# A change to a kernel

A Trainium2 kernel in raw Bass. Each change is traced through the code before it is run; then its result is given, and at the end why.

## The inputs

From the reference program:

~~~python
kernel_name = 'mk_gnn_preln_d4_gnn_r8_8dee88'
~~~

The reference program's inputs, by name, type and shape:

~~~text
x: float32 [12500, 128]
src: int32 [200000]
dst: int32 [200000]
edge_attr_128: float32 [200000, 128]
edge_weight: float32 [200000]
L0_gnn_u: float32 [1, 16]
L0_gnn_W1: float32 [272, 1024]
L0_gnn_b1: float32 [1024]
L0_gnn_W2: float32 [1024, 128]
L0_gnn_b2: float32 [128]
L1_gnn_w: float32 [128, 128]
L1_gnn_w_r: float32 [128, 128]
L1_gnn_att_w: float32 [384]
L1_gnn_loop_w: float32 [128, 128]
L2_gnn_W_src: float32 [128, 128]
L2_gnn_b_src: float32 [128]
L2_gnn_W_dst: float32 [128, 128]
L2_gnn_b_dst: float32 [128]
L3_gnn_batch_ptr: int32 [9]
L3_gnn_W_rel: float32 [128, 128]
L3_gnn_b_rel: float32 [128]
L3_gnn_W_root: float32 [128, 128]
L3_gnn_gamma: float32 [128]
L3_gnn_beta: float32 [128]
~~~

## The kernel

This version passes the check below. Parts that the changes do not touch are left out, as marked.

~~~python
import concourse.bass as bass
from concourse import mybir
from contextlib import ExitStack
F32 = mybir.dt.float32
I32 = mybir.dt.int32
U32 = mybir.dt.uint32
BF16 = mybir.dt.bfloat16
ALU = mybir.AluOpType
ACT = mybir.ActivationFunctionType
AX = mybir.AxisListType.X
D = 128
BE = 512
# ... lines 13 to 15 left out
CT = 13
CE = CT * 128
# ... lines 18 to 20 left out
def gnn(nc, x, src, dst, ea, ew, u, W1, b1, W2, b2, w, w_r, att, loop_w, Ws, bs, Wd, bd_,
        Wrel, brel, Wroot, gamma, beta, out):
    NN, NE = x.shape[0], src.shape[0]
    NBF = (NE - 4 * TP) // BE
    NR = NBF + 1
    NW = (NN + 127) // 128
# ... lines 27 to 33 left out
    NCK = (NE + CE - 1) // CE
# ... lines 35 to 37 left out
    NPC = 4 * NCK
    NITQ = (((NE + 3 * NCK * NW) // 4 + 127 * NW + 127) // 128 + UN - 1) // UN
    NBQ = NITQ * UN
    assert CE + 3 * 98 <= 4 * BE and NCK <= 128 and NITQ <= 128 and NBP >= 24 and NITQ >= 3
    def dram(name, shape, dt=F32):
        return nc.dram_tensor(name, shape, dt, kind="Internal").ap()
# ... lines 44 to 57 left out
    NC = max(NN + 132, 12632)
    AREA = sb("AREA", [128, 3 * NC])
# ... lines 60 to 65 left out
    GS = sb("GS", [128, UN, 4, TW])
    XR = sb("XR", [128, max(UN * BE, 4 * NPC, 5 * NBQ, 2 * NR * 4)])
    RNG = sb("RNG", [128, max(2 * NR, 8 * NCK, 2 * NBQ) + 2], I32)
    ID = sb("ID", [128, 128])
    IDB = sb("IDB", [128, 128], BF16)
    ONE = sb("ONE", [128, 128])
    ONB = sb("ONB", [128, 128], BF16)
    IO = sb("IO", [128, 128])
    IOB = sb("IOB", [128, 128], BF16)
# ... lines 75 to 78 left out
    GF = GS[:].rearrange("p s r f -> p (s r f)")
    PS = top.enter_context(nc.psum_tensor("PS", [128, 8, 512], F32))
# ... lines 81 to 84 left out
    class Phase:
# ... lines 86 to 90 left out
        def sem(self, name):
            if name not in self.s:
                nsem[0] += 1
                self.s[name] = nc.alloc_semaphore(name=f"{name}_{nsem[0]}")
            return self.s[name]
        def on(self, eng):
            def add(f):
                self.q[eng].append(f)
                return f
            return add
        def tile(self, shape, dt=F32, name="w"):
            self.nt += 1
            nsem[0] += 1
            return self.ctx.enter_context(nc.sbuf_tensor(f"{name}{nsem[0]}", shape, dt))
        def run(self):
# ... lines 106 to 114 left out
            nc.clear_and_free_semaphores(list(self.s.values()))
            nc.all_engine_barrier()
    def chain(e, sem):
        n = [0]
        def link(ins):
            n[0] += 1
            ins.then_inc(sem, 1)
            e.wait_ge(sem, n[0])
        return link
# ... lines 124 to 127 left out
    def p_const():
# ... lines 129 to 132 left out
        def _(e):
            link = chain(e, z)
            e.iota(IO[:], [[1, 128]], base=0, channel_multiplier=0, allow_small_or_imprecise_dtypes=True)
            e.iota(IP[:], [[0, 1]], base=0, channel_multiplier=1, allow_small_or_imprecise_dtypes=True)
            e.memset(ONE[:], 1.0)
            link(e.memset(ID[:], 0.0))
            link(e.affine_select(out=ID[:], in_=ID[:], compare_op=ALU.not_equal, fill=1.0, base=0,
                                 pattern=[[-1, 128]], channel_multiplier=1))
        @p.on("sync")
        def _(e):
            e.wait_ge(zr, 1)
            k = 0
            for t in (t2d, t3d, t4d):
                for o in range(NN, NX, 128):
                    m = min(128, NX - o)
                    e.dma_start(t[o:o + m, :], ZT[0:m, :]).then_inc(zr, 16)
                    k += 1
            e.wait_ge(zr, 1 + 16 * k)
        @p.on("vector")
        def _(e):
            e.memset(ZT[:], 0.0).then_inc(zr, 1)
            e.memset(DIN[:], 0.0)
            e.memset(DOUT[:], 0.0)
            e.memset(RNG[:], 0)
            e.wait_ge(z, 2)
            e.tensor_copy(IDB[:], ID[:])
            e.tensor_copy(ONB[:], ONE[:])
            e.tensor_copy(IOB[:], IO[:]).then_inc(c, 1)
            e.wait_ge(c, 1)
        p.run()
    def turn_rows(p, ready, pairs):
        tr, cp = p.sem("tr"), p.sem("cp")
        jobs = [(f, t, ci, r) for f, t in pairs for ci in range(NCH) for r in range(4)]
        @p.on("tensor")
        def _(e):
            e.wait_ge(*ready)
            for k, (f, t, ci, r) in enumerate(jobs):
                n = chunks[ci][1]
                if k >= 8:
                    e.wait_ge(cp, k - 7)
                v = f[0:n, ci, :].rearrange("b (p r) -> b r p", r=4)[:, r, :]
                e.transpose(PS[:, k % 8, 0:n], v, ID[0:n, 0:n]).then_inc(tr, 1)
        @p.on("vector")
        def _(e):
            for k, (f, t, ci, r) in enumerate(jobs):
                c0, n = chunks[ci]
                e.wait_ge(tr, k + 1)
                o = t.rearrange("p (b r) -> p b r", r=4)[:, c0:c0 + n, r]
                e.tensor_copy(o, PS[:, k % 8, 0:n]).then_inc(cp, 1)
            e.wait_ge(cp, len(jobs))
    def load_list(p, keys, full):
# ... lines 184 to 188 left out
        ld, st, dv, rs = (p.sem(n) for n in ("ld", "st", "dv", "rs"))
        nld = [0]
        @p.on("sync")
        def _(e):
            def put(o, i):
                e.dma_start(o, i).then_inc(ld, 16)
# ... lines 195 to 205 left out
        def _(e):
            e.wait_ge(ld, 16 * nld[0])
# ... lines 208 to 223 left out
        def _(e):
            e.wait_ge(dv, 3)
            for ci, (c0, n) in enumerate(chunks):
                e.dma_start(rngd[c0:c0 + n, :], rg[0:n, ci, :]).then_inc(st, 16)
            e.wait_ge(st, 16 * NCH)
            e.dma_start(RNG[0:1, 0:2 * NR], rngd.rearrange("(o r) t -> o (r t)", o=1)).then_inc(rs, 16)
            e.wait_ge(rs, 16)
        turn_rows(p, (dv, 3), [(fl[2], keys)] + [(fl[i], t) for i, t in full])
    B0 = AREA[:, NC:2 * NC]
    _o = [0]
    def take(n, dt=F32):
        v = B0[:, _o[0]:_o[0] + n]
        _o[0] += n
        return v if dt == F32 else v.bitcast(dt)
    MP = take(5 * NPC)
    SI = take(NPC, I32)
    V3 = take(128)
    HTS = take(1056)
# ... lines 242 to 248 stand in the diff
    YT = AREA[:, 2 * NC + 5300:3 * NC]
    assert _o[0] <= NC
    X0 = AREA[:, 0:NC]
    def p_lists():
        p = Phase()
        SF = AB[:, 0, NR * 4:NR * 8]
        load_list(p, KLD, [(1, SF)])
        @p.on("vector")
        def _(e):
            e.tensor_copy(IDX, SF).then_inc(p.sem("ix"), 1)
            e.wait_ge(p.sem("ix"), 1)
        p.run()
    def p_cells():
        p = Phase()
# ... lines 263 to 280 stand in the diff
            def put(o, i):
                e.dma_start(o, i).then_inc(ld, 16)
                nld[0] += 1
            for t, d in ((SI_, src), (DI_, dst), (EWC, ew)):
                if n > 1:
                    put(t[0:n - 1, :], d[0:(n - 1) * CE].rearrange("(c k) -> c k", k=CE))
                put(t[n - 1:n, 0:NL], d[(n - 1) * CE:NE].rearrange("(c k) -> c k", c=1))
            for o in range(NL, CE, NL):
                m = min(NL, CE - o)
                put(DI_[n - 1:n, o:o + m], dst[(n - 1) * CE:(n - 1) * CE + m].rearrange("(c k) -> c k", c=1))
            if NL < CE:
                e.wait_ge(pz, 2)
                put(SI_[n - 1:n, NL:CE], PADI[:, 0:CE - NL])
# ... lines 294 to 300 stand in the diff
            e.wait_ge(st, 32)
        @p.on("gpsimd")
# ... lines 303 to 313 stand in the diff
            for a, v in ((0, COP), (3, EWE)):
                for i in range(3):
                    if k:
                        e.wait_ge(wp, k)
                    e.tensor_copy(fv[:, :, a + i], v).then_inc(wp, 1)
                    k += 1
                    if i < 2:
                        e.wait_ge(wp, k)
                        e.tensor_tensor(v, v, fv[:, :, a + i], ALU.subtract).then_inc(wp, 1)
                        k += 1
            e.wait_ge(wp, k)
        @p.on("vector")
        def _(e):
            link = chain(e, dv)
            e.wait_ge(ld, 16 * nld[0])
            link(e.tensor_copy(DF[0:n], DI_[0:n]))
# ... lines 330 to 336 stand in the diff
            link(e.tensor_scalar(DF[0:n], DF[0:n], mn[0:n, 0:1], None, ALU.subtract))
# ... lines 338 to 366 stand in the diff
            link(e.tensor_tensor_scan(TBI[:], ONS[:], TB[:], 0.0, ALU.mult, ALU.add))
            link(e.tensor_tensor(TB[:], TBI[:], TB[:], ALU.subtract))
            link(e.scalar_tensor_tensor(out=DQ[0:n], in0=TB[0:n], scalar=128.0, in1=PRE[0:n], op0=ALU.mult, op1=ALU.add))
            link(e.tensor_tensor(DQ[0:n], DQ[0:n], LBG[0:n], ALU.subtract))
            e.tensor_copy(DD[0:n, 0:1], DQ[0:n, 0:1])
            link(e.tensor_tensor(DD[0:n, 1:98], DQ[0:n, 1:98], DQ[0:n, 0:97], ALU.subtract))
            e.nop().then_inc(mm, 1)
            e.wait_ge(mm, 4)
            e.tensor_copy(LBT[0:98, :], PS[0:98, 4, 0:n])
            e.tensor_copy(TBT[0:98], PS[0:98, 6, 0:1])
            link(e.tensor_copy(DT[0:98], PS[0:98, 5, 0:n]))
            d3 = DD3.rearrange("p (k t) -> p t k", t=3) if (3 * NCK) % 2 == 0 else DD3[:, 0:3 * NCK].rearrange("p (k t) -> p t k", t=3)
# ... lines 379 to 381 left out
            link(e.tensor_tensor(DR[1][0:98], DR[0][0:98], d3[0:98, 1, :], ALU.subtract))
            e.tensor_copy(d3[0:98, 2, :], DR[1][0:98])
            link(e.tensor_scalar(WG[0:98], IOX[0:98], TBT[0:98, 0:1], None, ALU.is_ge))
            e.nop().then_inc(mm, 1)
            e.wait_ge(mm, 6)
            for q in range(0, NBQ, 512):
                m = min(512, NBQ - q)
                i = e.tensor_scalar(IOX[:, q:q + m], PS[:, 6 + q // 512, 0:m], float(NW - 1), None, ALU.min)
            link(i)
            o = RNG[64:65, 0:2 * NBQ].rearrange("o (b t) -> o b t", t=2)
            e.tensor_scalar(o[:, :, 0], IOX[64:65, :], 128.0, None, ALU.mult)
            e.tensor_scalar(o[:, :, 1], IOX[64:65, :], 128.0, 1.0, ALU.mult, ALU.add)
# ... lines 394 to 412 stand in the diff
            e.transpose(PS[0:98, 4, 0:n], LBG[0:n], ID[0:n, 0:n])
            e.transpose(PS[0:98, 5, 0:n], DD[0:n], ID[0:n, 0:n])
            e.transpose(PS[0:98, 6, 0:128], TBI[:], ID[:]).then_inc(mm, 1)
            e.wait_ge(mm, 5)
            for q in range(0, NBQ, 512):
# ... lines 418 to 495 stand in the diff
    def p_perm():
        p = Phase()
        n = NCK
        y0 = NPC + 4
        PIH = [YT[:, y0 + 832 * i:y0 + 832 * i + 832].bitcast(BF16).rearrange("p (t k) -> p t k", k=128) for i in range(3)]
        y0 += 3 * 832
        OHG = [YT[:, y0 + 256 * i:y0 + 256 * i + 256].bitcast(BF16) for i in range(2)]
        y0 += 512
        OH6 = [YT[:, y0 + 104 * i:y0 + 104 * i + 104].bitcast(BF16).rearrange("p (t k) -> p t k", k=16) for i in range(3)]
        y0 += 312
        PAY = [YT[:, y0 + 624 * i:y0 + 624 * i + 624].bitcast(BF16).rearrange("p (t k f) -> p t k f", k=16, f=6)
               for i in range(3)]
        IOG = YT[:, y0 + 1872:y0 + 2384]
        h6, py, ph, og, mp, mg, ev, io, eg = (p.sem(k) for k in ("h6", "py", "ph", "og", "mp", "mg", "ev", "io", "eg"))
        @p.on("gpsimd")
        def _(e):
            e.iota(IOG, [[1, 512]], base=0, channel_multiplier=0, allow_small_or_imprecise_dtypes=True).then_inc(io, 1)
            fv = FLD.rearrange("p (c t f) -> p c t f", t=CT, f=6)
            for c in range(n):
                e.wait_ge(h6, c + 1)
                if c >= 3:
                    e.wait_ge(mp, c - 2)
                e.tensor_tensor(PAY[c % 3], OH6[c % 3].unsqueeze(3).to_broadcast([128, CT, 16, 6]),
                                fv[:, c, :, :].unsqueeze(2).to_broadcast([128, CT, 16, 6]), ALU.mult).then_inc(py, 1)
        @p.on("vector")
        def _(e):
            e.wait_ge(io, 1)
            lv = LP.rearrange("p (c t) -> p c t", t=CT)
            for c in range(n):
                if c >= 3:
                    e.wait_ge(py, c - 2)
                e.tensor_tensor(OH6[c % 3], IOB[:, 0:16].unsqueeze(1).to_broadcast([128, CT, 16]),
# ... lines 528 to 537 stand in the diff
            for q in range(0, n, 42):
                m = min(42, n - q)
                e.wait_ge(mg, q + m)
                e.tensor_reduce(GQR[:, 4 * q:4 * q + 4 * m], PS[:, 4 + q // 42, 0:12 * m].rearrange("p (k t) -> p k t", t=3),
                                AX, ALU.add).then_inc(eg, 1)
            e.wait_ge(eg, (n + 41) // 42)
        @p.on("tensor")
        def _(e):
            for c in range(n):
                e.wait_ge(ph, c + 1)
                e.wait_ge(py, c + 1)
                if c >= 4:
                    e.wait_ge(ev, c - 3)
# ... lines 551 to 561 left out
        def _(e):
            for c in range(n):
                e.wait_ge(mp, c + 1)
                e.activation(PRAW[:, 96 * c:96 * c + 96], PS[:, c % 4, 0:96], ACT.Copy).then_inc(ev, 1)
            e.wait_ge(ev, n)
        p.run()
    def p_post():
# ... lines 569 to 581 left out
        GL, PRI, VM, GF_, T1, T2 = (XR[:, NPC * i:NPC * i + NPC] for i in range(6))
        GI, TI, TJ = (GF[:, NPC * i:NPC * i + NPC].bitcast(I32) for i in range(3))
        g, dv, st, tp, cp, pf, ac = (p.sem(k) for k in ("g", "dv", "st", "tp", "cp", "pf", "ac"))
        mv = MP.rearrange("p (b t) -> p b t", t=5)
        @p.on("gpsimd")
        def _(e):
            v = PF.rearrange("p (b t) -> p b t", t=5)
            e.memset(v[:, :, 0:4], 255.0).then_inc(pf, 1)
            e.memset(v[:, :, 4], 0.0).then_inc(pf, 1)
            e.iota(GL, [[0, NCK], [128, 4]], base=0, channel_multiplier=1, allow_small_or_imprecise_dtypes=True)
            e.iota(PRI, [[128, NPC]], base=0, channel_multiplier=1, allow_small_or_imprecise_dtypes=True).then_inc(g, 1)
        @p.on("sync")
        def _(e):
            e.wait_ge(pf, 2)
            e.dma_start(keyd[0:128 * NBQ, :].rearrange("(p b) t -> p (b t)", p=128), PF).then_inc(st, 16)
            e.wait_ge(dv, 4)
            e.dma_start(kpd, KF).then_inc(st, 16)
            e.wait_ge(ac, 1)
            e.dma_start(ewpd, EWS).then_inc(st, 16)
            e.wait_ge(dv, 13)
            e.dma_start(gqd, GI).then_inc(st, 16)
            e.wait_ge(cp, 32)
            for i in range(2):
                e.dma_start(rowspd[i].rearrange("(c k) -> c k", c=n), RT[i][0:n].rearrange("c j r k -> c (j r k)")).then_inc(st, 16)
            e.wait_ge(st, 96)
# ... lines 607 to 636 left out
        def _(e):
            e.wait_ge(dv, 8)
            k = 0
            for f in (LOF, HIF):
                v = f.rearrange("p (c j r) -> p j r c", j=4, r=4)
                for j in range(4):
                    for r_ in range(4):
                        if k >= 8:
                            e.wait_ge(cp, k - 7)
                        e.transpose(PS[0:n, k % 8, 0:128], v[:, j, r_, :], ID[:]).then_inc(tp, 1)
                        k += 1
        @p.on("scalar")
        def _(e):
            e.wait_ge(dv, 1)
            e.activation(EWS, S2[:, :, 1], ACT.Copy).then_inc(ac, 1)
            k = 0
            for i in range(2):
                for j in range(4):
                    for r_ in range(4):
                        e.wait_ge(tp, k + 1)
                        e.activation(RT[i][0:n, j, r_, :], PS[0:n, k % 8, 0:128], ACT.Copy).then_inc(cp, 1)
                        k += 1
            e.wait_ge(cp, 32)
# ... lines 660 to 678 left out
    def edge_pass(p, nb, tail, width, part, keys, feats, ready, rstep, ACC, weight=None, count=False, srel=False):
        acc, mmd, oh, bd, dv, kx = (p.sem(n) for n in ("acc", "mmd", "oh", "bd", "dv", "kx"))
# ... lines 681 to 684 left out
        if srel:
            SF = [p.tile([128, 4]) for _ in range(2)]
            JK = [p.tile([128, 4, 128]) for _ in range(2)]
# ... lines 688 to 698 left out
        def _(e):
# ... lines 700 to 705 left out
            nu, na, nk, wp = (reg(e, x_) for x_ in ("nu", "na", "nk", "wp"))
# ... lines 707 to 733 left out
            def step(b, s, it, last):
                lo, hi = get(b, s, it, last)
                kl = keys[:, bass.ds(b * 4, 4)]
                with e.If(lo + width < hi):
                    e.wait_ge(kx, e.snap(nk))
                    linked(e.tensor_scalar(KX[:], kl, float(width), None, ALU.subtract))
                    with e.Fori(lo + width, hi, width) as wv:
                        e.wait_ge(kx, e.snap(nk))
                        sel(e, s, KX[:], b).then_inc(oh, 1)
# ... lines 743 to 746 left out
                sel(e, s, kl, b).then_inc(oh, 1)
# ... lines 748 to 764 left out
        def _(e):
            e.wait_ge(dv, 1)
# ... lines 767 to 772 left out
            def unit(s, m):
                k = e.snap(ku)
                e.wait_ge(oh, k)
# ... lines 776 to 796 left out
        if count:
            @p.on("scalar")
            def _(e):
                e.activation(R[0:1, :], ONE[0:1, 0:1].to_broadcast([1, NC]), ACT.Copy, scale=0.0).then_inc(rz, 1)
# ... lines 801 to 806 left out
                def again(s):
                    k = e.snap(kb)
                    e.wait_ge(oh, k)
                    e.wait_ge(mmd, k)
                    e.activation(SELB[:], SEL[s % 2][:], ACT.Copy).then_inc(ohb, 1)
                    e.reg_add(kb, kb, 1)
                def step(b, s, it, last):
# ... lines 814 to 819 left out
                    if srel:
                        e.wait_ge(sr, b + 1)
                        e.activation(SREL[:, bass.ds(b * 4, 4)], SF[s % 2][:], ACT.Copy).then_inc(sk, 1)
# ... lines 823 to 866 left out
        def _(e):
            for b in range(nb):
                s = b % UN
                if b >= UN:
                    e.wait_ge(bd, b - UN + 2)
                e.indirect_dma_start(GF[:, 512 * s:512 * s + 512], None, buf,
                                     bass.IndirectOffsetOnAxis(ap=idx[:, b:b + 1].bitcast(U32), axis=0)
                                     ).then_inc(ready[s], 16)
            for s in range(UN):
                e.wait_ge(ready[s], 16 * ((nb - 1 - s) // UN + 1))
        return ready
    def p_l0():
# ... lines 879 to 883 left out
        def _(e):
            for b in range(NBP):
                if b >= 12:
                    e.wait_ge(sc[b % 12], 16 * (b // 12))
                e.indirect_dma_start(keyd, bass.IndirectOffsetOnAxis(ap=SI[:, b:b + 1].bitcast(U32), axis=0),
                                     MP[:, 5 * b:5 * b + 5], None).then_inc(sc[b % 12], 16)
            for i in range(12):
                e.wait_ge(sc[i], 16 * ((NBP - 1 - i) // 12 + 1))
# ... lines 892 to 898 left out
    class Norm:
        def __init__(self, p, tag):
            self.p, self.t = p, tag
            self.st = [p.tile([128, 4, 6]) for _ in range(2)]
# ... lines 903 to 938 left out
    def l0_nodes(p):
# ... lines 940 to 958 left out
        t0, c0, ph, hd, py, pb = (p.sem(k) for k in ("t0", "c0", "ph", "hd", "py", "pb"))
# ... lines 960 to 1001 left out
        def _(e):
# ... lines 1003 to 1016 left out
            def mlp(g):
# ... lines 1018 to 1031 left out
                e.matmul(PS[0:n, 2, :], ONE[0:1, 0:n], B2[:].unsqueeze(1).to_broadcast([1, 4, D]), start=True, stop=False,
                         skip_group_check=True)
# ... lines 1034 to 1153 left out
    def p_flag():
# ... lines 1155 to 1157 left out
        def _(e):
            e.memset(R[32:33, :], M0).then_inc(p.sem("mi"), 1)
            e.memset(R[64:65, :], 0.0).then_inc(p.sem("mi"), 1)
            e.wait_ge(p.sem("mi"), 2)
# ... lines 1162 to 1177 left out
        ld, pr = p.sem("ld"), p.sem("pr")
        @p.on("sync")
        def _(e):
            e.dma_start(sdf.rearrange("(o f) -> o f", o=1), R[0:1, :]).then_inc(ld, 16)
            e.wait_ge(ld, 16)
            e.dma_start(T[:], sdf.rearrange("(p f) -> p f", p=8)).then_inc(ld, 16)
            e.wait_ge(pr, 1)
            for i in range(3):
                e.dma_start(sdd[i].rearrange("(p f) -> p f", p=8), Q[i][:]).then_inc(ld, 16)
            e.wait_ge(ld, 80)
        p.run()
    def p_l1():
# ... lines 1190 to 1305 left out
        def need(e, sem, b, back=0, more=0):
# ... lines 1307 to 1534 left out
        def _(e):
            for t, d in zip(raw, specs):
                e.dma_start(t[:], d).then_inc(wl, 16)
            for t, d in zip(rw, rows):
                e.dma_start(t[:], d.rearrange("(o f) -> o f", o=1)).then_inc(wl, 16)
        n = len(specs) + len(rows)
        @p.on("tensor")
        def _(e):
            e.wait_ge(wl, 16 * n)
            for k, t in enumerate(raw):
                if k:
                    e.wait_ge(wc, k)
                e.transpose(PS[:, 7, 0:128], t[:], ID[:]).then_inc(wt, 1)
            for k, t in enumerate(rw):
                e.wait_ge(wc, len(raw) + k)
                e.matmul(PS[:, 7, 0:128], ONE[0:1, :], t[:], start=True, stop=True).then_inc(wt, 1)
        @p.on("vector")
        def _(e):
            for k, t in enumerate(done + rep):
                e.wait_ge(wt, k + 1)
                e.tensor_copy(t[:], PS[:, 7, 0:128]).then_inc(wc, 1)
        return raw, done, rw, rep, wc, n
    def nodes(p, xin, hin, xout, turned, mm, evac, combine, finish, souts, ready, norm="act"):
        xl, gl = [p.sem(f"xl{i}") for i in range(3)], [p.sem(f"gl{i}") for i in range(3)]
        tp_, tc, pmm, ev, cb, fi = (p.sem(k) for k in ("tp", "tc", "pmm", "ev", "cb", "fi"))
        nr = Norm(p, "q")
        st = [[p.sem(f"st{a}_{i}") for i in range(3)] for a in range(len(souts) + 1)]
# ... lines 1562 to 1681 left out
    def p_l1_nodes():
        p = Phase()
        raw, wt_, _, _, wc, nw = weights(p, [w, w_r])
# ... lines 1685 to 1691 left out
        ll, wp, wq, dv, rin, rdn = (p.sem(k) for k in ("ll", "wp", "wq", "dv", "rin", "rdn"))
        cc, mkd = p.sem("cc"), p.sem("mkd")
        cn = [0]
# ... lines 1695 to 1708 left out
        def _(e):
            e.wait_ge(ll, 16)
            e.wait_ge(wc, nw)
            e.matmul(PS[:, 7, 0:128], raw[0][:], LW[:], start=True, stop=True).then_inc(wp, 1)
        @p.on("scalar")
        def _(e):
            e.wait_ge(rin, 1)
            e.activation(TMP[:], TMP[:], ACT.Sqrt).then_inc(rdn, 1)
# ... lines 1717 to 1733 left out
        def mm(e, g, n):
# ... lines 1735 to 1775 left out
    def p_keys():
# ... lines 1777 to 1779 left out
        ld, dv, tp, cp, st = (p.sem(k) for k in ("ld", "dv", "tp", "cp", "st"))
# ... lines 1781 to 1783 left out
        def _(e):
            e.dma_start(QA, keyd[0:128 * NBQ, :].rearrange("(p b) t -> p (b t)", p=128)).then_inc(ld, 16)
            e.dma_start(KP, kpd).then_inc(ld, 16)
            e.dma_start(GQ, gqd).then_inc(ld, 16)
            e.wait_ge(cp, 4 * UN)
            e.dma_start(rowsqd.rearrange("(i s) k -> i (s k)", s=UN), RT.rearrange("i s r k -> i (s r k)")).then_inc(st, 16)
            e.wait_ge(st, 16)
            e.wait_ge(ld, 48)
        @p.on("vector")
        def _(e):
            e.wait_ge(ld, 48)
            e.tensor_copy(KQ.rearrange("p (b r) -> p b r", r=4), qv[:, :, 0:4])
            e.tensor_copy(GP, qv[:, :, 4]).then_inc(dv, 1)
        @p.on("tensor")
        def _(e):
            e.wait_ge(dv, 1)
            for k in range(4 * UN):
                if k >= 8:
                    e.wait_ge(cp, k - 7)
                e.transpose(PS[0:NITQ, k % 8, 0:128], kv[:, k // 4, k % 4, :], ID[:]).then_inc(tp, 1)
        @p.on("scalar")
        def _(e):
            for k in range(4 * UN):
                e.wait_ge(tp, k + 1)
                e.activation(RT[:, k // 4, k % 4, :], PS[0:NITQ, k % 8, 0:128], ACT.Copy).then_inc(cp, 1)
            e.wait_ge(cp, 4 * UN)
# ... lines 1810 to 1819 left out
    def past(e, sem, b, back, each=1):
# ... lines 1821 to 1823 left out
    def produce_q(table):
# ... lines 1825 to 1837 left out
        ra, rb, kb, oh, gm, ev = (p.sem(k) for k in ("ra", "rb", "kb", "oh", "gm", "ev"))
        st = [p.sem(f"st{s}") for s in range(UN)]
# ... lines 1840 to 1922 left out
    UP = 8
    def produce_p(table):
# ... lines 1925 to 1939 left out
        tb, kb, oh, gm, ev, k2, fl, pq = (p.sem(k) for k in ("tb", "kb", "oh", "gm", "ev", "k2", "fl", "pq"))
        un, bg, gl, gr_, gs, pc = (p.sem(k) for k in ("un", "bg", "gl", "gr", "gs", "pc"))
        st = [p.sem(f"st{s}") for s in range(UP)]
# ... lines 1943 to 1972 left out
        def _(e):
# ... lines 1974 to 1993 left out
            with e.Else():
                def unit(b, wv, n):
                    e.wait_ge(un, n)
                    e.dma_start(TS[0], table[bass.ds(wv, 128), :]).then_inc(gl, 16)
                    e.dma_start(RW[0][:, 0, :], bv[:, bass.ds(b, 1), :].rearrange("d b k -> d (b k)")).then_inc(gr_, 16)
                def after(b, n):
                    e.wait_ge(un, n)
                    e.dma_start(pv[bass.ds(b, 1)].rearrange("b p k -> (b p) k"), OUT[0]).then_inc(gs, 16)
                e.nop().then_inc(gs, 16)
                units(e, unit, None, after)
                e.wait_ge(gs, 16 * NBP + 16)
        @p.on("gpsimd")
        def _(e):
# ... lines 2007 to 2021 left out
            with e.Else():
                def unit(b, wv, n):
                    e.wait_ge(gl, n * 16)
# ... lines 2025 to 2028 left out
        def _(e):
            f = flag(e)
            with e.If(f <= 128):
                def step(b, s, it):
                    e.wait_ge(gm, b + 1)
                    past(e, st[s], it, 1, 16)
                    e.activation(OUT[s], PS[:, 2 + s % 2, :], ACT.Copy).then_inc(ev, 1)
# ... lines 2036 to 2039 left out
        def _(e):
            sv = RNG[32:33, 0:8 * NCK].rearrange("o (c t) -> o c t", t=8)
            e.tensor_tensor(SP_[32:33, :], sv[:, :, 1], sv[:, :, 0], ALU.subtract).then_inc(fl, 1)
# ... lines 2043 to 2045 left out
            e.tensor_reduce(FL[0:1, 0:1], SP_[32:33, :], AX, ALU.max).then_inc(fl, 1)
# ... lines 2047 to 2051 left out
            with e.If(f <= 128):
                def step(b, s, it):
                    e.wait_ge(kb, b + 1)
                    past(e, gm, b, 2)
                    e.tensor_scalar(OHT[s % 2], PS[:, s % 2, :], IP[:, 0:1], None, ALU.is_equal).then_inc(oh, 1)
                peeled(e, NBP, UP, step)
            with e.Else():
                e.nop().then_inc(un, 1)
                def first(b):
                    e.wait_ge(gs, b * 16 + 16)
# ... lines 2062 to 2065 left out
                def unit(b, wv, n):
                    e.wait_ge(kb, n)
                    e.wait_ge(pq, n + b)
                    e.tensor_scalar(OHT[0], PS[:, 0, :], PC[:, 0:1], None, ALU.is_equal).then_inc(oh, 1)
                    e.wait_ge(oh, n)
# ... lines 2071 to 2076 left out
        def _(e):
# ... lines 2078 to 2085 left out
            with e.If(f <= 128):
# ... lines 2087 to 2090 left out
                def step(b, s, it):
# ... lines 2092 to 2096 left out
                    e.wait_ge(oh, b + 1)
# ... lines 2098 to 2102 left out
            with e.Else():
                def unit(b, wv, n):
                    e.wait_ge(gr_, n * 16)
                    e.matmul(PS[:, 0, :], K2, RW[0][:, 0, :], start=True, stop=True).then_inc(kb, 1)
                    e.wait_ge(oh, n)
# ... lines 2108 to 2116 left out
            def _(e):
                for g in range(NG - 1):
                    e.dma_start(flat(HK[g], grows[g]), rowsl(h2d, g)).then_inc(p.sem("hk"), 16)
                if NG > 1:
                    e.wait_ge(p.sem("hk"), 16 * (NG - 1))
        if weight is not None:
            @p.on("sync")
            def _(e):
                e.dma_start(weight, ewpd).then_inc(p.sem("wl"), 16)
            @p.on("vector")
            def _(e):
                e.wait_ge(p.sem("wl"), 16)
# ... lines 2129 to 2133 left out
            def _(e):
                e.wait_ge(p.sem("edone"), 1)
        p.run()
    def p_l2f():
# ... lines 2138 to 2142 left out
    def p_out_degrees():
# ... lines 2144 to 2146 left out
        mm, dg, rt, dv, sc, ro = (p.sem(k) for k in ("mm", "dg", "rt", "dv", "sc", "ro"))
        ld, st, sa = p.sem("ld"), p.sem("st"), p.sem("sa")
        HB = HK + [GF[:, 0:512].rearrange("p (j f) -> p j f", j=4)]
        @p.on("tensor")
        def _(e):
            for g in range(NG):
                n = grows[g]
                for j in range(4):
                    i = e.matmul(PS[0:n, 6, 4 * g + j:4 * g + j + 1], jp(R[0:1, :], g)[:, j, :], ONE[0:1, 0:1],
                                 start=True, stop=True)
            i.then_inc(mm, 1)
        @p.on("scalar")
        def _(e):
# ... lines 2160 to 2162 left out
            for g in range(1, NG, 3):
                e.wait_ge(ld, 16)
# ... lines 2165 to 2169 left out
        def _(e):
            e.dma_start(flat(HB[NG - 1], grows[NG - 1]), rowsl(h2d, NG - 1)).then_inc(ld, 16)
            a, b = 0, 0
            for g in range(NG):
# ... lines 2174 to 2179 left out
                e.dma_start(rowsl(t3d, g), flat(HB[g], grows[g])).then_inc(st, 16)
            e.wait_ge(st, 16 * NG)
        @p.on("vector")
        def _(e):
            link = chain(e, dv)
            n, c = grows[NG - 1], 4 * (NG - 1)
            e.wait_ge(mm, 1)
# ... lines 2187 to 2195 left out
            e.wait_ge(ld, 16)
# ... lines 2197 to 2205 left out
    def p_l2_nodes():
        p = Phase()
        raw, mats, _, rep, wc, nw = weights(p, [Ws, Wd], [bs, bd_])
        Q, P2S, TY = p.tile([128, 4, D]), p.tile([128, 4, D]), p.tile([1, 1])
        dv, cc = p.sem("dv"), p.sem("cc")
        @p.on("vector")
        def _(e):
            link = chain(e, dv)
            e.wait_ge(wc, nw)
            e.tensor_scalar(mats[0][:], mats[0][:], 0.5, None, ALU.mult)
            e.tensor_scalar(mats[1][:], mats[1][:], 0.5, None, ALU.mult)
            link(e.tensor_tensor(rep[0][:], rep[0][:], rep[1][:], ALU.add))
            link(e.tensor_scalar(rep[0][:], rep[0][:], 0.5, None, ALU.mult))
        def mm(e, g, n):
# ... lines 2220 to 2228 left out
        def combine(e, g, n):
# ... lines 2230 to 2235 left out
            e.tensor_tensor(Q[0:n], Q[0:n], rep[0][0:n].unsqueeze(1).to_broadcast([n, 4, D]), ALU.add).then_inc(cc, 1)
# ... lines 2237 to 2240 left out
        nodes(p, x2d, None, x3d, False, mm, evac, combine, finish, [(t4d, HO, p.sem("q5"))], (dv, 2))
# ... lines 2242 to 2245 left out
    def p_l3_nodes():
# ... lines 2247 to 2249 left out
        dv, ff = p.sem("dv"), p.sem("ff")
        @p.on("vector")
        def _(e):
            link = chain(e, dv)
            e.wait_ge(wc, nw)
            link(e.tensor_scalar(RC[:], DIN[:], 1.0, None, ALU.max))
            e.tensor_tensor(mats[1][:], mats[1][:], ID[:], ALU.add)
            link(e.reciprocal(RC[:], RC[:]))
        def mm(e, g, n):
# ... lines 2259 to 2274 left out
        def finish(e, g, n, nr):
            s = g % 2
            Y = SC[s][0:n]
            for j in range(4):
                i = e.tensor_scalar(Y[:, j, :], Y[:, j, :], nr.rs[s][0:n, j:j + 1], nr.nm[s][0:n, j:j + 1],
                                    ALU.mult, ALU.add)
            i.then_inc(nr.f, 1)
            e.wait_ge(nr.f, g + 1)
            e.tensor_tensor(Y, Y, rep[1][0:n].unsqueeze(1).to_broadcast([n, 4, D]), ALU.mult).then_inc(ff, 1)
            e.wait_ge(ff, 2 * g + 1)
            e.tensor_tensor(Y, Y, rep[2][0:n].unsqueeze(1).to_broadcast([n, 4, D]), ALU.add).then_inc(ff, 1)
            e.wait_ge(ff, 2 * g + 2)
            return e.scalar_tensor_tensor(out=TO[s][0:n], in0=Y, scalar=0.0, in1=XT3[g % 3][0:n],
# ... lines 2288 to 2294 stand in the diff
        "L0_gnn_b2", "L1_gnn_w", "L1_gnn_w_r", "L1_gnn_att_w", "L1_gnn_loop_w", "L2_gnn_W_src", "L2_gnn_b_src",
        "L2_gnn_W_dst", "L2_gnn_b_dst", "L3_gnn_W_rel", "L3_gnn_b_rel", "L3_gnn_W_root", "L3_gnn_gamma",
        "L3_gnn_beta"]
def kernel(**inputs):
    import numpy as _np
    import concourse.bacc as _bacc
    from concourse import mybir as _mybir
    from concourse.bass_utils import run_bass_kernel_spmd as _run
    nc = _bacc.Bacc("TRN2", target_bir_lowering=False, num_devices=1, dynamic_dma_scratch_size=8192)
    arrays, args = {}, []
    for name in _INS:
        a = _np.ascontiguousarray(inputs[name])
# ... lines 2307 to 2313 left out
~~~

## The check

Each version is built for the chip and then run in the instruction-level simulator with its race detector on. The run must end, and the outputs must be finite and agree with the reference within bounds. A version can fail by a data race, a semaphore race, a deadlock, NaN or inf, wrong values, a read of memory that it has not written, or a refusal by the build. The simulator fills memory that was never written with NaN and refuses most reads of bytes that still belong to an earlier tile.

## Change 1, to the kernel above

~~~diff
--- before.py
+++ after.py
@@ -242,7 +242,7 @@
     H1S = take(512)
     LISTEND = _o[0]
     AWP, COP, EWE, WP, LP = (take(NCK * CT) for _ in range(5))
-    LB4, LBT = AREA[:, 2 * NC + 5000:2 * NC + 5098], AREA[:, 2 * NC + 5100:2 * NC + 5100 + NCK]
+    LBT = AREA[:, 2 * NC + 5100:2 * NC + 5100 + NCK]
     DD3 = AREA[:, 2 * NC:2 * NC + (3 * NCK + 1) // 2].bitcast(BF16)
     LOWB = AREA[:, 2 * NC + 200:2 * NC + 264].bitcast(BF16)
     FLD = AREA[:, 2 * NC + 264:2 * NC + 264 + 3 * NCK * CT].bitcast(BF16)
@@ -263,18 +263,11 @@
         n = NCK
         S, DI, AWC, COC, EWC, DF, CSF = (X0[:, CE * i:CE * i + CE] for i in range(7))
         SI_, DI_ = S.bitcast(I32), DI.bitcast(I32)
-        AWB = YT[:, 0:CE // 2].bitcast(BF16)
-        JK = [YT[:, CE // 2 * (i + 1):CE // 2 * (i + 2)].bitcast(BF16) for i in range(4)]
         PADI, PADZ = (AREA[0:1, 2 * NC + 264 + CE * i:2 * NC + 264 + CE * (i + 1)] for i in range(2))
         PADI = PADI.bitcast(I32)
-        LOWF, IOX = p.tile([128, 128]), p.tile([128, NBQ])
-        CNT, NGR, LBI, LBG, TB, TBI, PRE, DQ, DD, ONS = (p.tile([128, 98]) for _ in range(10))
-        CTI, DT, WG = p.tile([128, 98], I32), p.tile([128, NCK]), p.tile([128, NBQ], BF16)
-        DR, TBT = [p.tile([128, NCK]) for _ in range(2)], p.tile([128, 1])
         mn, mx, rg = p.tile([128, 1]), p.tile([128, 1]), p.tile([128, 8], I32)
         wr, at3 = p.tile([128, 128]), p.tile([128, 1])
-        ld, lw, pz, g, dv, cn, mm, tp, cp, st, wp = (p.sem(k) for k in (
-            "ld", "lw", "pz", "g", "dv", "cn", "mm", "tp", "cp", "st", "wp"))
+        ld, lw, pz, dv, mm, tp, cp, st, wp = (p.sem(k) for k in ("ld", "lw", "pz", "dv", "mm", "tp", "cp", "st", "wp"))
         nld = [0]
         @p.on("sync")
         def _(e):
@@ -294,7 +287,7 @@
                 put(EWC[n - 1:n, NL:CE], PADZ[:, 0:CE - NL])
             e.dma_start(wr[:], w_r).then_inc(lw, 16)
             e.dma_start(at3[:], att[2 * D:3 * D].rearrange("(p o) -> p o", o=1)).then_inc(lw, 16)
-            e.wait_ge(dv, 11)
+            e.wait_ge(dv, 9)
             e.dma_start(rngp, rg[0:n, :]).then_inc(st, 16)
             e.wait_ge(st, 16)
             e.dma_start(RNG[32:33, 0:8 * n], rngp.rearrange("(o c) t -> o (c t)", o=1)).then_inc(st, 16)
@@ -303,11 +296,6 @@
         def _(e):
             e.memset(PADI, 127 * 128).then_inc(pz, 1)
             e.memset(PADZ, 0.0).then_inc(pz, 1)
-            e.memset(LOWF[:], 1.0).then_inc(g, 1)
-            e.wait_ge(g, 1)
-            e.affine_select(out=LOWF[:], in_=LOWF[:], compare_op=ALU.is_gt, fill=0.0, base=0,
-                            pattern=[[1, 128]], channel_multiplier=-1).then_inc(g, 1)
-            e.iota(IOX[:], [[1, NBQ]], base=0, channel_multiplier=0, allow_small_or_imprecise_dtypes=True).then_inc(g, 1)
             e.wait_ge(cp, 3 * CT)
             k = 0
             fv = FLD.rearrange("p (k t) -> p k t", t=6)
@@ -330,7 +318,6 @@
             link(e.tensor_scalar(DI_[0:n], SI_[0:n], 127, None, ALU.bitwise_and))
             link(e.tensor_scalar(SI_[0:n], SI_[0:n], 7, None, ALU.arith_shift_right))
             e.tensor_copy(AWC[0:n], SI_[0:n])
-            e.tensor_copy(AWB[0:n], SI_[0:n])
             e.tensor_copy(CSF[0:n], DI_[0:n])
             e.tensor_reduce(mn[0:n], DF[0:n], AX, ALU.min)
             link(e.tensor_reduce(mx[0:n], DF[0:n], AX, ALU.max))
@@ -338,29 +325,171 @@
             link(e.scalar_tensor_tensor(out=COC[0:n], in0=DF[0:n], scalar=256.0, in1=CSF[0:n], op0=ALU.mult, op1=ALU.add))
             link(e.tensor_scalar(CSF[0:n], AWC[0:n], 127.0, None, ALU.is_lt))
             link(e.scalar_tensor_tensor(out=COC[0:n], in0=COC[0:n], scalar=1.0, in1=CSF[0:n], op0=ALU.add, op1=ALU.mult))
-            link(e.memset(CNT[:], 0.0))
             for j in range(4):
                 e.tensor_copy(rg[0:n, 2 * j:2 * j + 1], mn[0:n])
                 i = e.tensor_scalar(rg[0:n, 2 * j + 1:2 * j + 2], mx[0:n], 1.0, None, ALU.add)
             link(i)
+            e.wait_ge(mm, 1)
+            link(e.tensor_copy(V3, PS[:, 7, 0:128]))
+        @p.on("tensor")
+        def _(e):
+            e.wait_ge(dv, 8)
+            k = 0
+            for a in (AWC, COC, EWC):
+                if a is COC:
+                    e.wait_ge(dv, 9)
+                for t in range(CT):
+                    if k >= 4:
+                        e.wait_ge(cp, k - 3)
+                    e.transpose(PS[:, k % 4, 0:n], a[0:n, 128 * t:128 * t + 128], ID[0:n, 0:n]).then_inc(tp, 1)
+                    k += 1
+            e.wait_ge(lw, 32)
+            e.matmul(PS[:, 7, 0:128], at3[:, 0:1].to_broadcast([128, 128]), wr[:], start=True, stop=True).then_inc(mm, 1)
+        @p.on("scalar")
+        def _(e):
+            k = 0
+            for t_ in (AWP, COP, EWE):
+                for t in range(CT):
+                    e.wait_ge(tp, k + 1)
+                    e.activation(t_.rearrange("p (c t) -> p t c", t=CT)[:, t, :], PS[:, k % 4, 0:n], ACT.Copy).then_inc(cp, 1)
+                    k += 1
+            e.wait_ge(cp, 3 * CT)
+        p.run()
+    NGA = X0[:, 0:98 * NCK]
+    nid = dram("nid", (NCK * 98,))
+    def p_rank():
+        p = Phase()
+        n, k5 = NCK, 5
+        W = 98 * k5
+        OHA = [YT[:, 637 * i:637 * i + 637].bitcast(BF16).rearrange("p (t a) -> p t a", a=98) for i in range(2 * k5)]
+        TM = [GF[:, 1274 * i:1274 * i + 1274].rearrange("p (t a) -> p t a", a=98) for i in range(2)]
+        MSK, LBI = XR[:, 0:W], XR[:, W:2 * W]
+        SUM = [XR[:, 2 * W + W * i:3 * W + W * i] for i in range(2)]
+        CTI = XR[:, 4 * W:5 * W].bitcast(I32)
+        LOWF = p.tile([128, 128])
+        oh, tt, rk, ga, gs, sm, sl, dv, g, lb, st = (p.sem(k) for k in (
+            "oh", "tt", "rk", "ga", "gs", "sm", "sl", "dv", "g", "lb", "st"))
+        sets = [list(range(c, min(n, c + k5))) for c in range(0, n, k5)]
+        @p.on("gpsimd")
+        def _(e):
+            e.memset(MSK, 1.0).then_inc(g, 1)
+            e.memset(LOWF[:], 1.0).then_inc(g, 1)
+            e.wait_ge(g, 2)
+            e.memset(MSK.rearrange("p (c a) -> p c a", a=98)[:, :, 0], 0.0)
+            e.affine_select(out=LOWF[:], in_=LOWF[:], compare_op=ALU.is_gt, fill=0.0, base=0,
+                            pattern=[[1, 128]], channel_multiplier=-1).then_inc(g, 1)
+        @p.on("sync")
+        def _(e):
+            e.wait_ge(gs, 5 * len(sets))
+            e.dma_start(nid.rearrange("(o k) -> o k", o=1), NGA[0:1, :]).then_inc(st, 16)
+            e.wait_ge(st, 16)
+        @p.on("vector")
+        def _(e):
+            e.wait_ge(g, 3)
+            e.tensor_copy(LOWB, LOWF[:]).then_inc(lb, 1)
+            gl = chain(e, gs)
+            def hot(c):
+                if c >= 2 * k5:
+                    e.wait_ge(rk, c - 2 * k5 + 1)
+                    e.wait_ge(sm, c - 2 * k5 + 1)
+                e.tensor_tensor(OHA[c % (2 * k5)], IOB[:, 0:98].unsqueeze(1).to_broadcast([128, CT, 98]),
+                                AWP[:, CT * c:CT * c + CT].unsqueeze(2).to_broadcast([128, CT, 98]), ALU.is_equal
+                                ).then_inc(oh, 1)
+            def pick(c, q):
+                if c >= 2:
+                    e.wait_ge(sl, c - 1)
+                v = SUM[q % 2][:, 98 * (c % k5):98 * (c % k5) + 98]
+                e.tensor_tensor(TM[c % 2], OHA[c % (2 * k5)], v.unsqueeze(1).to_broadcast([128, CT, 98]), ALU.mult
+                                ).then_inc(sm, 1)
+                e.wait_ge(sm, c + 1)
+                e.tensor_reduce(LP[:, CT * c:CT * c + CT], TM[c % 2], AX, ALU.add).then_inc(sl, 1)
+            def begins(q):
+                m = 98 * len(sets[q])
+                ng = NGA[:, W * q:W * q + m]
+                e.wait_ge(tt, sets[q][-1] + 1)
+                gl(e.tensor_scalar(CTI[:, 0:m], PS[:, q % 2, 0:m], 3.0, None, ALU.add))
+                gl(e.tensor_scalar(CTI[:, 0:m], CTI[:, 0:m], 2, None, ALU.arith_shift_right))
+                gl(e.tensor_copy(ng, CTI[:, 0:m]))
+                gl(e.tensor_tensor_scan(LBI[:, 0:m], MSK[:, 0:m], ng, 0.0, ALU.mult, ALU.add))
+                gl(e.tensor_tensor(LBI[:, 0:m], LBI[:, 0:m], ng, ALU.subtract))
+                e.wait_ge(rk, sets[q][-1] + 1)
+                if q >= 2:
+                    e.wait_ge(sm, sets[q - 2][-1] + 1)
+                e.scalar_tensor_tensor(out=SUM[q % 2][:, 0:m], in0=LBI[:, 0:m], scalar=4.0, in1=PS[:, 2 + q % 2, 0:m],
+                                       op0=ALU.mult, op1=ALU.add).then_inc(ga, 1)
+                e.wait_ge(ga, q + 1)
+            for c in sets[0]:
+                hot(c)
+            for q in range(len(sets)):
+                if q + 1 < len(sets):
+                    for c in sets[q + 1]:
+                        hot(c)
+                begins(q)
+                for c in sets[q]:
+                    pick(c, q)
+            e.wait_ge(sl, n)
+            link = chain(e, dv)
+            k = NCK * CT
+            av, wv = AWP.rearrange("p (c t) -> p c t", t=CT), WP.rearrange("p (c t) -> p c t", t=CT)
+            link(e.memset(WP, 0.0))
+            for d in range(1, CT):
+                q = YT[:, (d % 2) * k:(d % 2 + 1) * k].rearrange("p (c t) -> p c t", t=CT)[:, :, d:CT]
+                link(e.tensor_tensor(q, av[:, :, d:CT], av[:, :, 0:CT - d], ALU.is_equal))
+                link(e.tensor_tensor(wv[:, :, d:CT], wv[:, :, d:CT], q, ALU.add))
+            PO, T1 = YT[:, 0:k].bitcast(I32), YT[:, k:2 * k].bitcast(I32)
+            T2 = YT[:, 2 * k:3 * k].bitcast(I32)
+            link(e.tensor_tensor(LP, LP, WP, ALU.add))
+            link(e.tensor_copy(PO, LP))
+            link(e.tensor_scalar(T1, PO, 2, 127, ALU.arith_shift_right, ALU.bitwise_and))
+            link(e.tensor_copy(WP, T1))
+            link(e.tensor_scalar(T2, PO, 9, None, ALU.arith_shift_right))
+            link(e.tensor_scalar(T2, T2, 2, None, ALU.arith_shift_left))
+            link(e.tensor_scalar(T1, PO, 3, None, ALU.bitwise_and))
+            link(e.tensor_tensor(T1, T1, T2, ALU.add))
+            link(e.tensor_copy(LP, T1))
+        @p.on("tensor")
+        def _(e):
+            e.wait_ge(lb, 1)
+            for q, s in enumerate(sets):
+                if q >= 2:
+                    e.wait_ge(ga, q - 1)
+                for c in s:
+                    o = 98 * (c % k5)
+                    e.wait_ge(oh, c + 1)
+                    for v, b, sem_ in ((ONB[:], 0, tt), (LOWB, 2, rk)):
+                        for t in range(CT):
+                            i = e.matmul(PS[:, b + q % 2, o:o + 98], v, OHA[c % (2 * k5)][:, t, :], start=(t == 0),
+                                         stop=(t == CT - 1), skip_group_check=True)
+                        i.then_inc(sem_, 1)
+        p.run()
+    def p_bases():
+        p = Phase()
+        n = NCK
+        LOWF, IOX = p.tile([128, 128]), p.tile([128, NBQ])
+        NGR, LBI, LBG, TB, TBI, PRE, DQ, DD, ONS = (p.tile([128, 98]) for _ in range(9))
+        CTI, DT, WG = p.tile([128, 98], I32), p.tile([128, NCK]), p.tile([128, NBQ], BF16)
+        DR, TBT = [p.tile([128, NCK]) for _ in range(2)], p.tile([128, 1])
+        ld, g, dv, mm = (p.sem(k) for k in ("ld", "g", "dv", "mm"))
+        @p.on("sync")
+        def _(e):
+            e.dma_start(NGR[0:n], nid.rearrange("(c a) -> c a", a=98)).then_inc(ld, 16)
+        @p.on("gpsimd")
+        def _(e):
+            e.memset(LOWF[:], 1.0).then_inc(g, 1)
+            e.wait_ge(g, 1)
+            e.affine_select(out=LOWF[:], in_=LOWF[:], compare_op=ALU.is_gt, fill=0.0, base=0,
+                            pattern=[[1, 128]], channel_multiplier=-1).then_inc(g, 1)
+            e.iota(IOX[:], [[1, NBQ]], base=0, channel_multiplier=0, allow_small_or_imprecise_dtypes=True).then_inc(g, 1)
+        @p.on("vector")
+        def _(e):
+            link = chain(e, dv)
+            e.wait_ge(ld, 16)
+            e.wait_ge(g, 3)
             link(e.memset(ONS[:], 1.0))
-            for a in range(NW):
-                if a >= 4:
-                    e.wait_ge(cn, a - 3)
-                e.tensor_scalar(JK[a % 4][0:n], AWB[0:n], float(a), None, ALU.is_equal, ALU.add,
-                                accum_out=CNT[0:n, a:a + 1]).then_inc(cn, 1)
-            e.wait_ge(cn, NW)
-            e.wait_ge(g, 3)
-            e.tensor_copy(LOWB, LOWF[:])
-            link(e.tensor_scalar(CTI[0:n], CNT[0:n], 3.0, None, ALU.add))
-            link(e.tensor_scalar(CTI[0:n], CTI[0:n], 2, None, ALU.arith_shift_right))
-            link(e.tensor_copy(NGR[0:n], CTI[0:n]))
             link(e.tensor_tensor_scan(LBI[0:n], ONS[0:n], NGR[0:n], 0.0, ALU.mult, ALU.add))
             link(e.tensor_tensor(LBG[0:n], LBI[0:n], NGR[0:n], ALU.subtract))
-            link(e.tensor_scalar(LB4[0:n], LBG[0:n], 4.0, None, ALU.mult))
             e.wait_ge(mm, 2)
             link(e.tensor_scalar(CTI[:], PS[:, 4, 0:98], 127.0, None, ALU.add))
-            e.tensor_copy(V3, PS[:, 7, 0:128])
             e.tensor_copy(PRE[0:n], PS[0:n, 5, 0:98])
             link(e.tensor_scalar(CTI[:], CTI[:], 7, None, ALU.arith_shift_right))
             link(e.tensor_copy(TB[:], CTI[:]))
@@ -394,19 +523,8 @@
             link(e.tensor_scalar(RNG[96:97, 0:NBQ], IOX[96:97, :], 384.0, None, ALU.mult))
         @p.on("tensor")
         def _(e):
-            e.wait_ge(dv, 8)
-            k = 0
-            for a in (AWC, COC, EWC):
-                if a is COC:
-                    e.wait_ge(dv, 9)
-                for t in range(CT):
-                    if k >= 4:
-                        e.wait_ge(cp, k - 3)
-                    e.transpose(PS[:, k % 4, 0:n], a[0:n, 128 * t:128 * t + 128], ID[0:n, 0:n]).then_inc(tp, 1)
-                    k += 1
-            e.wait_ge(lw, 32)
-            e.matmul(PS[:, 7, 0:128], at3[:, 0:1].to_broadcast([128, 128]), wr[:], start=True, stop=True)
-            e.wait_ge(dv, 17)
+            e.wait_ge(ld, 16)
+            e.wait_ge(g, 3)
             e.matmul(PS[:, 4, 0:98], ONE[0:n, :], NGR[0:n], start=True, stop=True).then_inc(mm, 1)
             e.matmul(PS[0:n, 5, 0:98], LOWF[0:n, 0:n], NGR[0:n], start=True, stop=True).then_inc(mm, 1)
             e.wait_ge(mm, 3)
@@ -418,78 +536,6 @@
                 m = min(512, NBQ - q)
                 i = e.matmul(PS[:, 6 + q // 512, 0:m], ONB[0:98, :], WG[0:98, q:q + m], start=True, stop=True)
             i.then_inc(mm, 1)
-        @p.on("scalar")
-        def _(e):
-            k = 0
-            for t_ in (AWP, COP, EWE):
-                for t in range(CT):
-                    e.wait_ge(tp, k + 1)
-                    e.activation(t_.rearrange("p (c t) -> p t c", t=CT)[:, t, :], PS[:, k % 4, 0:n], ACT.Copy).then_inc(cp, 1)
-                    k += 1
-            e.wait_ge(cp, 3 * CT)
-        p.run()
-    def p_rank():
-        p = Phase()
-        n = NCK
-        OHA = [YT[:, 637 * i:637 * i + 637].bitcast(BF16).rearrange("p (t a) -> p t a", a=98) for i in range(3)]
-        TM = [YT[:, 1911 + 1274 * i:3185 + 1274 * i].rearrange("p (t a) -> p t a", a=98) for i in range(2)]
-        oh, rk, sm, sl, dv = (p.sem(k) for k in ("oh", "rk", "sm", "sl", "dv"))
-        @p.on("vector")
-        def _(e):
-            def hot(c):
-                if c >= 3:
-                    e.wait_ge(rk, c - 2)
-                for t in range(CT):
-                    k = CT * c + t
-                    i = e.tensor_scalar(OHA[c % 3][:, t, :], IOB[:, 0:98], AWP[:, k:k + 1], None, ALU.is_equal)
-                i.then_inc(oh, 1)
-            def pick(c):
-                e.wait_ge(rk, c + 1)
-                if c >= 2:
-                    e.wait_ge(sl, c - 1)
-                e.tensor_tensor(TM[c % 2], OHA[c % 3], PS[:, c % 3, 0:98].unsqueeze(1).to_broadcast([128, CT, 98]),
-                                ALU.mult).then_inc(sm, 1)
-                e.wait_ge(sm, c + 1)
-                e.tensor_reduce(LP[:, CT * c:CT * c + CT], TM[c % 2], AX, ALU.add).then_inc(sl, 1)
-            hot(0)
-            if n > 1:
-                hot(1)
-            for c in range(n):
-                if c + 2 < n:
-                    hot(c + 2)
-                pick(c)
-            e.wait_ge(sl, n)
-            link = chain(e, dv)
-            k = NCK * CT
-            av, wv = AWP.rearrange("p (c t) -> p c t", t=CT), WP.rearrange("p (c t) -> p c t", t=CT)
-            link(e.memset(WP, 0.0))
-            for d in range(1, CT):
-                q = X0[:, (d % 2) * k:(d % 2 + 1) * k].rearrange("p (c t) -> p c t", t=CT)[:, :, d:CT]
-                link(e.tensor_tensor(q, av[:, :, d:CT], av[:, :, 0:CT - d], ALU.is_equal))
-                link(e.tensor_tensor(wv[:, :, d:CT], wv[:, :, d:CT], q, ALU.add))
-            PO, T1 = X0[:, 0:k].bitcast(I32), X0[:, k:2 * k].bitcast(I32)
-            T2 = X0[:, 2 * k:3 * k].bitcast(I32)
-            link(e.tensor_tensor(LP, LP, WP, ALU.add))
-            link(e.tensor_copy(PO, LP))
-            link(e.tensor_scalar(T1, PO, 2, 127, ALU.arith_shift_right, ALU.bitwise_and))
-            link(e.tensor_copy(WP, T1))
-            link(e.tensor_scalar(T2, PO, 9, None, ALU.arith_shift_right))
-            link(e.tensor_scalar(T2, T2, 2, None, ALU.arith_shift_left))
-            link(e.tensor_scalar(T1, PO, 3, None, ALU.bitwise_and))
-            link(e.tensor_tensor(T1, T1, T2, ALU.add))
-            link(e.tensor_copy(LP, T1))
-        @p.on("tensor")
-        def _(e):
-            for c in range(n):
-                if c >= 3:
-                    e.wait_ge(sm, c - 2)
-                e.matmul(PS[:, c % 3, 0:98], ID[0:n, c:c + 1].to_broadcast([n, 128]), LB4[0:n, :], start=True, stop=False,
-                         skip_group_check=True)
-                e.wait_ge(oh, c + 1)
-                for t in range(CT):
-                    i = e.matmul(PS[:, c % 3, 0:98], LOWB, OHA[c % 3][:, t, :], start=False, stop=(t == CT - 1),
-                                 skip_group_check=True)
-                i.then_inc(rk, 1)
         p.run()
     PRAW = X0[:, 0:96 * NCK]
     GQR = YT[:, 0:NPC]
@@ -528,10 +574,9 @@
                                 lv[:, c, :].unsqueeze(2).to_broadcast([128, CT, 16]), ALU.is_equal).then_inc(h6, 1)
                 if c >= 3:
                     e.wait_ge(mp, c - 2)
-                for t in range(CT):
-                    k = CT * c + t
-                    i = e.tensor_scalar(PIH[c % 3][:, t, :], IOB[:], WP[:, k:k + 1], None, ALU.is_equal)
-                i.then_inc(ph, 1)
+                e.tensor_tensor(PIH[c % 3], IOB[:].unsqueeze(1).to_broadcast([128, CT, 128]),
+                                WP[:, CT * c:CT * c + CT].unsqueeze(2).to_broadcast([128, CT, 128]), ALU.is_equal
+                                ).then_inc(ph, 1)
                 if c >= 2:
                     e.wait_ge(mg, c - 1)
                 e.tensor_scalar(OHG[c % 2][0:98, :], IOG[0:98, :], LBT[0:98, c:c + 1], None, ALU.is_ge).then_inc(og, 1)
@@ -2288,7 +2333,7 @@
                                           op0=ALU.max, op1=ALU.add)
         SC = nodes(p, x3d, t4d, None, True, mm, evac, combine, finish, [(out, TO, None)], (dv, 2), norm="dve")
         p.run()
-    for phase in (p_const, p_lists, p_cells, p_rank, p_perm, p_post, p_l0, p_flag, p_l1, p_l1_nodes, p_keys, p_l2f,
+    for phase in (p_const, p_lists, p_cells, p_rank, p_bases, p_perm, p_post, p_l0, p_flag, p_l1, p_l1_nodes, p_keys, p_l2f,
                   p_out_degrees, p_l2b, p_l2_nodes, p_l3, p_l3_nodes):
         phase()
 _INS = ["x", "src", "dst", "edge_attr_128", "edge_weight", "L0_gnn_u", "L0_gnn_W1", "L0_gnn_b1", "L0_gnn_W2",
~~~

### Trace

1. Hunks in order.
- Names: `LB4` goes, `LBT` stays at 2NC+5100.
- `p_cells`: drops `AWB`, `JK`, the count tiles and semaphores `g`, `cn`. Sync now waits `dv` 9. `LOWF`/`IOX` leave gpsimd. Vector drops the window counts and copies `V3` after `mm` 1. The tensor and scalar blocks move up.
- `p_rank`: rewritten in sets of five chunks. It uses ten `OHA` slots in `YT`, `TM` in `GF`, and `MSK`, `LBI`, `SUM`, `CTI` in `XR`. PSUM banks are 0/1 for counts and 2/3 for ranks, `NGA` is in `X0`, and DRAM `nid` is new.
- `p_bases`: new phase, loads `NGR` from `nid`, then the old base arithmetic in banks 4 to 7.
- `p_perm`: one `tensor_tensor` builds `PIH`.
- Phase list: `p_bases` stands between rank and perm.

2. `dv` count in `p_cells`. Links: DF 1, DI_ 2, SI_ 3, mx 4, DF minus mn 5, COC 6, CSF 7, COC 8, rg 9, V3 10. PE's `wait_ge(dv, 8)` covers AWC and COC, and its later 9 is reached without help from PE. Sync's 9 is the `rg` link, so `rngp` reads finished data. Vector then waits `mm` 1, given by the `at3` matmul after `lw` 32. Nothing in PE's transposes waits for link 10: no cycle. Scalar reads banks 0 to 3 and vector reads bank 7, so they share no bank. gpsimd's FLD writes wait `cp` 39, which comes after the loads that read PADI.

3. Space in `p_rank`. YT has NC-5300, at least 7332 columns, and ten slots take 6370. One slot is 637*2 = 1274 = 13*98 bf16. `XR` needs 5*490 = 2450. `TM` needs 2548 in GF. Does GF reach? UN is unprinted. FLD from 264 up to the old LB4 at 5000 suggests NCK about 121. With roughly 200,000 edges NBQ is about 558, and `NITQ <= 128` then forces UN of at least 5, while the gather slices `512 * s` give 2560 columns or more. This fits. `p_post` takes six NPC slices of XR, 2904 columns, and the new 2450 lie inside. `NGA` is 98*121 = 11858, below 12632.

4. Is anything live overwritten? X0 held cell inputs, dead once the `p_cells` barrier is passed. AWP, COP, EWE, WP, LP and V3 are in B0 and are not scratch here. FLD ends near 4983, below YT at 5300. LOWB at 200 to 264 is clear of FLD. `p_perm` and `p_post` themselves reuse YT, XR and GF for scratch. The part of GF from 1452 to 2548 is the less visible piece. It is gather staging, and the lines that might keep a list there are left out.

5. Loop of sets, n = 121: 25 sets, the last is [120]. Vector issues hot(0..4), hot(5..9), begins(0), pick(0..4), hot(10..14), begins(1), and so on. hot(10) waits `rk` 1 and `sm` 1. PE does chunk 0 after `oh` 1, and pick(0) has already been issued. This releases slot 0 from both readers; PE's count matmuls of chunk 0 precede the rank ones, and MATMULs complete in program order.
A middle trip: hot(60) waits `rk` 51 and `sm` 51, with chunk 50 in set 10. Vector has picked sets up to 10 before it, since set 12's hots precede begins(11). PE's set 10 needs `ga` 9, given by begins(8). No cycle.
Last: q = 24, m = 98, NGA slice 11760 to 11858, waits `tt` 121 and `rk` 121. PE's set 24 needs `ga` 23, from begins(22). This is met.

6. PSUM. Can PE write bank 0 while vector reads it? PE's set 2 waits `ga` 1, incremented by the `SUM` instruction of begins(0). That instruction is behind the linked CTI read of bank 0 and itself reads bank 2. Meanwhile PE may be on set 1 in banks 1 and 3. Within set 0, vector waits for the set's last `tt`, after which PE writes bank 2 only. For the rank bank it waits the last `rk`. No same-bank pair overlaps.

7. Five groups in one bank each use start=True. Does chunk 1's start damage chunk 0's columns? The Trainium skill's PSUM page says `first_mm` clears bits and not data over the bank. Chunk 0's group of 13 is closed before chunk 1's begins in that bank, since PE alternates ONB's group and LOWB's group in different banks. Columns 98*(c%5) up to 490 stay within 512. The values survive.

8. Do the sums match the old ones? LOWF keeps 1 where m-k > 0, so the LOWB product counts earlier partitions over all t. WP later adds earlier t in the same partition, as before. The ONB product counts every edge of the chunk in window a, on all partitions. Pads carry 127 and match no column below 98. CTI is (count+3)>>2. The scan computes MSK*state+ng, with MSK zero at each chunk's column 0, so it restarts per chunk; subtracting ng gives the exclusive base. 4*LBI + rank equals the former bank content with LB4. fp32 holds these small integers exactly.

9. Vector hazards. `TM[c % 2]` waits `sl` c-1, so the reduce of c-2 is done. `SUM[q % 2]` waits `sm` of the last pick in set q-2. `LBI` and `CTI` are rewritten only after `ga` q+1 was waited. The MSK column memset carries no increment. It waits `g` 2 first, and the following affine_select on the same queue gives `g` 3. Each Q7 core does its share of the memset before its share of the select, and the select completes only when all cores have, so vector's wait covers it.

10. Tail of `p_rank`. The scratch moved from X0 to YT, 3*1573 = 4719 columns over old OHA slots. PE has finished with them: vector waited `rk` 121; its own reads ended by `sl` 121. NGA is thus untouched while sync stores it, and sync waits `gs` 125 = 5*25, past every ng write, then `st` 16.

11. `p_bases`. Sync loads [121, 98] from nid, a complete store from the phase before, separated by the barrier. PE waits `ld` 16 and `g` 3 before reading NGR and LOWF. Vector waits both too. `mm` goes PE 1, 2, vector 3, PE 4, vector 5, PE 6, each side waiting in turn. NGR is written before its scan, and ONS is linked. TBT is read from bank 6 before the nop that lets PE rewrite that bank. The missing final wait on sync is covered by vector's `ld` wait before the semaphores are cleared. LBT and DD3 are written here, ahead of `p_perm`.

12. Operand rules. The new `tensor_tensor` forms take bf16 IOB and fp32 AWP or WP with stride-0 broadcasts, like the retained OH6 line; the VectorE model converts to fp32 internally. All start at partition 0, so no differing-quadrant inputs arise. In the SUM instruction PSUM appears as one input only. `PIH` is 832*2 = 1664 = 13*128 elements, and its reuse wait `mp` c-2 stands before it.

13. Weighing. No ordering gap, wrong count or illegal operand emerged. The riskiest new access is PE refilling banks q%2 and 2+q%2, closed by `e.wait_ge(ga, q - 1)`; next is OHA slot reuse, closed by the `rk` and `sm` waits in `hot`. What remains is unprinted: the exact size of GF and other uses of it or of `LB4`. The forecast is a pass.

Verdict before the run: it passes the check (chance of passing: 88 in 100).

### Result

The version passed the check. It also gave the right result on a Trainium2 chip.

## Why change 1 passed

A near version failed with a data race:

~~~text
RaceCondition: Single-core race (core 0)
WRITE(AREA) without proper synchronization with prior op READ(AREA) that updates st_40 to 16, but this WRITE only waited on st_40 >= 0. The prior op is SDMA packets on HWDGE queue of SP (qSPDynamicHW) engines 0 (#41 on engine 0).
Prior Instruction I-614 :  SP DMACopy wait:S[gs_34]>=125 out=[dt.float32@nid_set:[[11858, 1], [1, 11858]]] in=[dt.float32@AREA_set:[[37896, 1], [1, 11858]]] queue=qSPDynamicHW mode=Copy oob_is_err=True cce_op=AluOpType.bypass single_packet=False ant_dge_precooked=True  update:S[st_40]+=16
[cut]
~~~

From that version to this one:

~~~diff
--- before.py
+++ after.py
@@ -434,9 +434,9 @@
             link(e.memset(WP, 0.0))
             for d in range(1, CT):
-                q = X0[:, (d % 2) * k:(d % 2 + 1) * k].rearrange("p (c t) -> p c t", t=CT)[:, :, d:CT]
+                q = YT[:, (d % 2) * k:(d % 2 + 1) * k].rearrange("p (c t) -> p c t", t=CT)[:, :, d:CT]
                 link(e.tensor_tensor(q, av[:, :, d:CT], av[:, :, 0:CT - d], ALU.is_equal))
                 link(e.tensor_tensor(wv[:, :, d:CT], wv[:, :, d:CT], q, ALU.add))
-            PO, T1 = X0[:, 0:k].bitcast(I32), X0[:, k:2 * k].bitcast(I32)
-            T2 = X0[:, 2 * k:3 * k].bitcast(I32)
+            PO, T1 = YT[:, 0:k].bitcast(I32), YT[:, k:2 * k].bitcast(I32)
+            T2 = YT[:, 2 * k:3 * k].bitcast(I32)
             link(e.tensor_tensor(LP, LP, WP, ALU.add))
             link(e.tensor_copy(PO, LP))
~~~

The likeliest break is the tail of `p_rank`. The change puts each window's group count, (count + 3) >> 2, in `NGA = X0[:, 0:98 * NCK]`, and sync stores row 0 of them to `nid` after `wait_ge(gs, 5 * len(sets))`, which is 125. The vector tail waits on `sl` and its own `dv`, never on `st`, so nothing orders its scratch writes after the store's read.

In this version the scratch is `q = YT[:, (d % 2) * k:(d % 2 + 1) * k]`, with `PO`, `T1`, `T2` also in YT: columns 0 to 4719, over finished `OHA` slots. The store reads AREA columns 0 to 11858, and YT starts at 2*12632 + 5300 = 30564.

The near version differs only in naming `X0` on those lines. Its message shows I-614 reading [1, 11858] of AREA, and an AREA write that "only waited on st_40 >= 0". The message does not name the writer; it is likely the first `is_equal` into columns 1573 to 3146. The rule comes from the message: a compute write to bytes a DMA still reads needs proper synchronization with that DMA, here a wait for its full count, 16.

The old `p_rank` also used X0 as scratch, but stored nothing from X0 in that phase. Bank reuse holds through `e.wait_ge(ga, q - 1)`, and slot reuse through the `rk` and `sm` waits in `hot`.

The trace in hindsight. Step 10 decided it: it saw the scratch move "from X0 to YT", counted 3*1573 = 4719 columns, and closed the store with `gs` 125 = 5*25, the value the message prints. Step 13 ranked bank refill as riskiest and left this place out of its ranking, though the near version broke exactly here. The message confirms NCK 121 (11858 = 98*121) and NC 12632 (37896/3), which step 3 partly inferred. Steps 3 and 4 rested on left-out lines for UN, the width of GF and other uses of GF; the pass settles that the build and the checks accept them. The chip run was of the passing version; the near version on a chip is not run.

To carry over. When a change adds a DMA that stores from a shared region late in a phase, check every later compute write in that phase against the stored range; each must be ordered after the DMA's completion, for example by a wait for its completion count, or use other bytes.
